# Relational graph layer with residual add and layer normalisation

A Trainium2 kernel in raw Bass, and a series of changes to it. Each change is traced through the code, then its result is given.

The kernel works through eight batches as 32 adjacency units: the sync queue loads them into eight slots, the Vector engine turns each into byte masks, the Tensor engine transposes them, and the Scalar engine expands them into `maskT` and sums each row. The Tensor engine multiplies the masks with `x` split into `x_hi` and `x_lo`, accumulating half a batch (for the last half, a quarter) per `h_ps` bank, and then projects the copied sums through the weight, with the bias added by a matmul over `bias_parts`. The Vector engine adds `x` and measures the rows, GpSimd computes scales and shifts, and the Vector and Scalar engines share the normalisation. The row sums show whether any adjacency value other than 0 or 1 occurs; only then does a fallback branch redo the work for all four relations. Semaphore counts written by hand order all buffers and slots.

## The reference

~~~python
import numpy as np
import jax
import jax.numpy as jnp
def _softmax(x, axis=-1):
    return jax.nn.softmax(x, axis=axis)
def _gelu(x):
    return jax.nn.gelu(x, approximate=True)
def _silu(x):
    return jax.nn.silu(x)
def _sigmoid(x):
    return jax.nn.sigmoid(x)
def _layernorm(x, axis=-1, eps=1e-05):
    m = jnp.mean(x, axis=axis, keepdims=True)
    v = jnp.var(x, axis=axis, keepdims=True)
    return (x - m) / jnp.sqrt(v + eps)
def _scatter_add(tgt, idx, src, axis=0):
    return tgt.at[idx].add(src)
def _segment_sum(src, seg, n):
    return jax.ops.segment_sum(src, seg, n)
kernel_name = 'mk_adj_resnorm_d1_adj_r2_f619af'
def setup_inputs(seed: int=0):
    np.random.seed(seed)
    _w = jnp.asarray
    def _rec_inputs():
        import jax
        import jax.numpy as jnp
        _gk = jax.random.key(seed)
        x = -0.0002928 + 1 * jax.random.normal(jax.random.fold_in(_gk, 1), (8, 1024, 128), jnp.float32)
        _w = (1.0 + jnp.arange(1024, dtype=jnp.float32)) ** (-0.5)
        _w = _w / _w.mean()
        _pij = jnp.clip(0.015625 * _w[:, None] * _w[None, :], 0.0, 1.0)
        _a = jax.random.uniform(jax.random.fold_in(_gk, 2), (8, 1024, 1024)) < _pij
        adj = _a.astype(jnp.int32)
        return (x, adj)
    x, adj = _rec_inputs()
    def _L0_gnn_setup():
        import jax, jax.numpy as jnp
        import numpy as np
        B, N, D_IN, D_OUT, R = (8, 1024, 128, 128, 4)
        key = jax.random.key(seed)
        k1, k2, k3, k4 = jax.random.split(key, 4)
        x = jax.random.normal(k1, (B, N, D_IN), dtype=jnp.float32)
        adj = jnp.zeros((1,), dtype=jnp.float32)
        relation = jax.random.randint(k2, (B, N, N), 0, R + 1, dtype=jnp.int32)
        weight = jax.random.normal(k3, (R, D_IN, D_OUT), dtype=jnp.float32) * 0.05
        bias = jax.random.normal(k4, (D_OUT,), dtype=jnp.float32) * 0.05
        return {'x': x, 'adj': adj, 'relation': relation, 'weight': weight, 'bias': bias}
    _L0_gnn_all = _L0_gnn_setup()
    _L0_gnn_in = {k: v for k, v in _L0_gnn_all.items() if k in ('adj', 'weight', 'bias')}
    del _L0_gnn_all
    return {'x': x, 'adj': adj, 'L0_gnn_adj': _L0_gnn_in['adj'], 'L0_gnn_weight': _L0_gnn_in['weight'], 'L0_gnn_bias': _L0_gnn_in['bias']}
def reference(x, adj, L0_gnn_adj, L0_gnn_weight, L0_gnn_bias):
    import jax
    import jax.numpy as jnp
    def _L0_gnn_ref(x, adj, relation, weight, bias):
        import jax, jax.numpy as jnp
        import numpy as np
        B, N, D_IN, D_OUT, R = (8, 1024, 128, 128, 4)
        rel_ids = jnp.arange(1, weight.shape[0] + 1, dtype=relation.dtype)
        masks = (relation[None] == rel_ids[:, None, None, None]).astype(x.dtype)
        h = jnp.einsum('rbnm,bmd->rbnd', masks, x)
        y = jnp.einsum('rbnd,rdo->bno', h, weight)
        return y + bias
    x = _layernorm(x + _L0_gnn_ref(x, L0_gnn_adj, adj, L0_gnn_weight, L0_gnn_bias), axis=-1)
    return x
_drawn_inputs = setup_inputs
def setup_inputs(seed=0):
    import zlib
    import numpy as np
    out = dict(_drawn_inputs(seed))
    spreads = {}
    factors = {}
    for name, (base, spread) in spreads.items():
        noise = np.random.default_rng([zlib.crc32(name.encode()), seed]).standard_normal(out[name].shape)
        drawn = base * np.exp(spread * noise) if base else spread * noise
        out[name] = jnp.asarray(drawn.astype(out[name].dtype))
    for name, factor in factors.items():
        out[name] = (out[name] * factor).astype(out[name].dtype)
    return out
~~~

## The kernel

This version passes the check below.

~~~python
import concourse.bass as bass
from concourse import mybir
from contextlib import ExitStack
WORD = 4
CH = 4
SET = 60.0
CAP = 2.0
FULL = 2048.5
TOP_BITS = 0xFFFFF000
def relational_layer(nc, x, adj, weight, bias, out):
    fp32, fp32r, bf16 = mybir.dt.float32, mybir.dt.float32r, mybir.dt.bfloat16
    code = mybir.dt.float8e5
    i32, u32, u8 = mybir.dt.int32, mybir.dt.uint32, mybir.dt.uint8
    ALU, ACT, AX = mybir.AluOpType, mybir.ActivationFunctionType, mybir.AxisListType
    B, N, D = x.shape
    R = weight.shape[0]
    P = 128
    TILES = N // P
    J = N // (WORD * P)
    O = TILES // CH
    OP = O * P
    HT = 2 * O
    UNITS = CH * B
    HALVES = 2 * B
    NADJ = 8
    NX = 4
    NMASK = 4
    NMT = 4
    NTOTAL = 3
    NBANK = 3
    NTP = 3
    NY = 2
    BANK = 512
    EPS = 1e-5
    LAST = B - 1
    PARTS = (0, 32, 64)
    x_p = x.rearrange("b (p t) d -> b p (t d)", p=P)
    out_p = out.rearrange("b (p t) d -> b p (t d)", p=P)
    adj_p = adj.rearrange("b (p c o) m -> b c p (o m)", p=P, c=CH)
    ctx = ExitStack()
    with ctx:
        def sb(name, shape, dt):
            return ctx.enter_context(nc.sbuf_tensor(name, shape, dt))
        def pb(name, shape, dt):
            return ctx.enter_context(nc.psum_tensor(name, shape, dt))
        def sem(name):
            return ctx.enter_context(nc.semaphore(name))
        adj_sb = sb("adj_sb", [P, NADJ, O * N], i32)
        mask = sb("mask", [P, NMASK, O * N], u8)
        maskT = sb("maskT", [P, NMT, J, WORD, OP], fp32r)
        counts = sb("counts", [P, UNITS], fp32)
        x_sb = sb("x_sb", [P, NX, TILES, D], fp32)
        x_top = sb("x_top", [P, TILES, D], u32)
        x_hi = sb("x_hi", [P, 2, TILES, D], fp32r)
        x_lo = sb("x_lo", [P, 2, TILES, D], fp32r)
        h_sb = sb("h_sb", [P, 2, HT, P], fp32)
        w_sb = sb("w_sb", [P, R, D], fp32)
        bias_rows = sb("bias_rows", [P, D], fp32)
        bias_rest = sb("bias_rest", [P, D], fp32)
        bias_fine = sb("bias_fine", [P, D], fp32)
        bias_parts = sb("bias_parts", [P, HT, D], bf16)
        spread = sb("spread", [P, P], bf16)
        identity = sb("identity", [P, P], fp32)
        ones = sb("ones", [P, P], fp32)
        power = sb("power", [P, TILES], fp32)
        total = sb("total", [P, NTOTAL, TILES, D], fp32)
        stats = sb("stats", [P, 2, TILES, 6], fp32)
        mean_var = sb("mean_var", [P, 2, TILES, 2], fp32)
        var_eps = sb("var_eps", [P, 2, TILES], fp32)
        minus_mean = sb("minus_mean", [P, 2, TILES], fp32)
        scale = sb("scale", [P, 2, TILES], fp32)
        shift = sb("shift", [P, 2, TILES], fp32)
        out_sb = sb("out_sb", [P, B, TILES, D], fp32)
        above = sb("above", [P, 2], fp32)
        warm = sb("warm", [P, BANK], bf16)
        scratch = sb("scratch", [P, R * CH + 2], fp32)
        act_scratch = sb("act_scratch", [P, R * CH + 1], fp32)
        flag = sb("flag", [1, 1], i32)
        h_all = adj_sb[:, CH:CH + 2].rearrange("d n w -> d (n w)").bitcast(fp32).rearrange(
            "d (r t p) -> d r t p", r=R, t=TILES)
        h_ps = pb("h_ps", [P, NBANK, BANK], fp32)
        y_ps = pb("y_ps", [P, NY, HT, D], fp32)
        tp_ps = pb("tp_ps", [P, NTP, BANK], fp32)
        weights_loaded = sem("weights_loaded")
        bias_cleared = sem("bias_cleared")
        bias_loaded = sem("bias_loaded")
        bias_split = sem("bias_split")
        const_set = sem("const_set")
        warm_set = sem("warm_set")
        scratch_set = sem("scratch_set")
        x_loaded = [sem(f"x_loaded{s}") for s in range(NX)]
        adj_loaded = [sem(f"adj_loaded{s}") for s in range(NADJ)]
        masked = sem("masked")
        turned = sem("turned")
        expanded = sem("expanded")
        topped = sem("topped")
        hi_made = sem("hi_made")
        lo_made = sem("lo_made")
        multiplied = sem("multiplied")
        h_copied = sem("h_copied")
        projected = sem("projected")
        added = sem("added")
        measured = sem("measured")
        aggregated = sem("aggregated")
        var_ready = sem("var_ready")
        negated = sem("negated")
        scaled = sem("scaled")
        shifted = sem("shifted")
        normed = sem("normed")
        act_normed = sem("act_normed")
        stored = sem("stored")
        flag_step = sem("flag_step")
        flag_counted = sem("flag_counted")
        flag_ready = sem("flag_ready")
        g_loaded = sem("g_loaded")
        g_topped = sem("g_topped")
        g_split = sem("g_split")
        g_masked = sem("g_masked")
        g_turned = sem("g_turned")
        g_expanded = sem("g_expanded")
        g_multiplied = sem("g_multiplied")
        g_h_copied = sem("g_h_copied")
        g_projected = sem("g_projected")
        g_added = sem("g_added")
        g_measured = sem("g_measured")
        g_aggregated = sem("g_aggregated")
        g_var_ready = sem("g_var_ready")
        g_scaled = sem("g_scaled")
        g_normed = sem("g_normed")
        g_stored = sem("g_stored")
        ALL = slice(0, TILES)
        HALF = [slice(0, HT), slice(HT, TILES)]
        QUARTER = [slice(c * O, (c + 1) * O) for c in range(CH)]
        def flat(tiles):
            return tiles.rearrange("p t d -> p (t d)")
        def upper(values):
            return values.bitcast(bf16).rearrange("p (d two) -> p two d", two=2)[:, 1, :]
        def load_adj(eng, b, ch, slot, done):
            eng.dma_start(adj_sb[:, slot], adj_p[b, ch]).then_inc(done, 16)
        def load_x(eng, b, slot, done):
            eng.dma_start(flat(x_sb[:, slot]), x_p[b]).then_inc(done, 16)
        def store(eng, b, place, tiles, done):
            eng.dma_start(out_p[b][:, tiles.start * D:tiles.stop * D], flat(out_sb[:, place, tiles])).then_inc(done, 16)
        def take_top(x_slot, done):
            nc.vector.tensor_scalar(flat(x_top[:, :]), flat(x_sb[:, x_slot]).bitcast(u32), TOP_BITS, None,
                                    ALU.bitwise_and).then_inc(done, 1)
        def take_lo(eng, x_slot, slot, done):
            eng.tensor_tensor(flat(x_lo[:, slot]), flat(x_sb[:, x_slot]), flat(x_top[:, :]).bitcast(fp32),
                              ALU.subtract).then_inc(done, 1)
        def turn_words(of, bank, done):
            words = of.bitcast(fp32).rearrange("p (o k j) -> p o j k", o=O, j=J)
            for j in range(J):
                for o in range(O):
                    place = (j * O + o) * P
                    last = nc.tensor.transpose(tp_ps[:, bank, place:place + P], words[:, o, j], identity[:, :])
            last.then_inc(done, 1)
        def turned_codes(bank):
            return tp_ps[:, bank].bitcast(code).rearrange("k (j q e) -> k j e q", j=J, e=WORD)
        def part_products(part, slot, places, bank, first, last_part):
            n = (places.stop - places.start) * OP
            for t in range(TILES):
                last = nc.tensor.matmul(h_ps[:, bank, 0:n], (x_hi, x_lo)[part][:, slot, t, :],
                                        maskT[:, places, t // WORD, t % WORD, :],
                                        start=(first and t == 0), stop=(last_part and t == TILES - 1))
            return last
        def spread_bias(y, tiles):
            n = tiles.stop - tiles.start
            nc.tensor.matmul(y[:, 0:n, :], spread[:, :], bias_parts[:, 0:n, :], start=True, stop=False)
        def project(h_of, y, relations, tiles, done, by):
            for n, s in enumerate(range(tiles.start, tiles.stop)):
                for r in range(relations):
                    last = nc.tensor.matmul(y[:, n, :], h_of(r)[:, s], w_sb[:, r, :], start=False,
                                            stop=(r == relations - 1 and s == tiles.stop - 1))
            last.then_inc(done, by)
        def measure_rows(slot, place, tiles, done, by):
            for s in range(tiles.start, tiles.stop):
                last = nc.vector.bn_stats(stats[:, slot, s, :], total[:, place, s, :])
            last.then_inc(done, by)
        def aggregate_rows(slot, tiles, done, by):
            for s in range(tiles.start, tiles.stop):
                last = nc.vector.bn_aggr(mean_var[:, slot, s, :], stats[:, slot, s, :])
            last.then_inc(done, by)
        def lift_variance(slot, tiles, done, by):
            nc.vector.tensor_scalar(var_eps[:, slot, tiles], mean_var[:, slot, tiles, 1], EPS, None, ALU.add).then_inc(done, by)
        def row_scales(slot, tiles, done, by):
            nc.gpsimd.tensor_tensor(scale[:, slot, tiles], var_eps[:, slot, tiles], power[:, tiles], ALU.pow).then_inc(done, by)
        def normalize(b, slot, place, tiles, done, by):
            for s in tiles:
                last = nc.vector.tensor_scalar(out_sb[:, b, s, :], total[:, place, s, :], mean_var[:, slot, s, 0:1],
                                               scale[:, slot, s:s + 1], ALU.subtract, ALU.mult)
            last.then_inc(done, by)
        block = ctx.enter_context(nc.Block())
        @block.sync
        def _(sp):
            def load_unit(u):
                if u >= NADJ:
                    sp.wait_ge(masked, u - NADJ + 1)
                load_adj(sp, u // CH, u % CH, u % NADJ, adj_loaded[u % NADJ])
            def load_batch(b):
                if b >= NX:
                    sp.wait_ge(added, CH * (b - NX + 1))
                load_x(sp, b, b % NX, x_loaded[b % NX])
            load_unit(0)
            load_batch(0)
            load_unit(1)
            sp.wait_ge(bias_cleared, 1)
            for q in PARTS:
                sp.dma_start(bias_rows[q:q + 1, :], bias.unsqueeze(0)).then_inc(bias_loaded, 16)
            sp.dma_start(w_sb[:, 0, :], weight[0]).then_inc(weights_loaded, 16)
            for u in range(2, UNITS):
                load_unit(u)
                if u % CH == 1 and u // CH + 1 < B:
                    load_batch(u // CH + 1)
                if u == 3:
                    load_batch(1)
            for b in range(LAST):
                sp.wait_ge(normed, CH * (b + 1))
                sp.wait_ge(act_normed, CH * (b + 1))
                store(sp, b, b, ALL, stored)
            sp.wait_ge(normed, CH * LAST + 2)
            sp.wait_ge(act_normed, CH * LAST + 2)
            store(sp, LAST, LAST, HALF[0], stored)
            for c in range(2):
                sp.wait_ge(normed, CH * LAST + 3 + c)
                sp.wait_ge(act_normed, CH * LAST + 3)
                store(sp, LAST, LAST, QUARTER[2 + c], stored)
            sp.wait_ge(flag_ready, 1)
            again = sp.value_load(flag[0:1, 0:1], min_val=0, max_val=P)
            sp.wait_ge(stored, 16 * (LAST + 3))
            with sp.If(again > 0):
                sp.dma_start(w_sb[:, 1:R, :], weight[1:R].rearrange("r d o -> d r o")).then_inc(weights_loaded, 16)
                sp.sem_inc(g_stored, 16)
                with sp.Fori(0, B) as b:
                    sp.wait_ge(g_stored, 16 * (b + 1))
                    load_x(sp, b, 0, g_loaded)
                    for ch in range(CH):
                        load_adj(sp, b, ch, ch, g_loaded)
                    sp.wait_ge(g_normed, b + 1)
                    store(sp, b, 0, ALL, g_stored)
                sp.wait_ge(g_stored, 16 * (B + 1))
            sp.end_ifs()
        @block.gpsimd
        def _(pool):
            nc.gpsimd.memset(warm[:, :], 0.0).then_inc(warm_set, 1)
            nc.gpsimd.memset(bias_rows[:, :], 0.0).then_inc(bias_cleared, 1)
            nc.gpsimd.memset(ones[:, :], 1.0).then_inc(const_set, 1)
            pool.wait_ge(const_set, 1)
            nc.gpsimd.affine_select(identity[:, :], ones[:, :], [[-1, P]], ALU.is_equal, 0.0, base=0,
                                    channel_multiplier=1).then_inc(const_set, 1)
            nc.gpsimd.memset(power[:, :], -0.5).then_inc(const_set, 1)
            nc.gpsimd.memset(spread[:, :], 1.0).then_inc(const_set, 1)
            nc.gpsimd.memset(bias_parts[:, :, :], 0.0).then_inc(bias_split, 1)
            def split_bias():
                pool.wait_ge(bias_loaded, 16 * len(PARTS))
                nc.gpsimd.tensor_tensor(bias_rest[:, :], bias_rows[:, :], upper(bias_rows[:, :]),
                                        ALU.subtract).then_inc(bias_split, 1)
                pool.wait_ge(bias_split, 2)
                nc.gpsimd.tensor_tensor(bias_fine[:, :], bias_rest[:, :], upper(bias_rest[:, :]),
                                        ALU.subtract).then_inc(bias_split, 1)
            def hi(b):
                pool.wait_ge(topped, b + 1)
                if b >= 2:
                    pool.wait_ge(multiplied, CH * (b - 1))
                nc.gpsimd.tensor_copy(flat(x_hi[:, b % 2]), flat(x_top[:, :]).bitcast(fp32)).then_inc(hi_made, 1)
            def lo(b):
                take_lo(nc.gpsimd, b % NX, b % 2, lo_made)
            def scales(b, tiles, count, by):
                pool.wait_ge(var_ready, count)
                if b >= 2:
                    pool.wait_ge(normed, CH * (b - 1))
                    pool.wait_ge(act_normed, CH * (b - 1))
                nc.gpsimd.tensor_scalar(minus_mean[:, b % 2, tiles], mean_var[:, b % 2, tiles, 0], -1.0, 0.0,
                                        ALU.mult, ALU.add).then_inc(negated, by)
                row_scales(b % 2, tiles, scaled, by)
                pool.wait_ge(scaled, count)
                pool.wait_ge(negated, count)
                nc.gpsimd.tensor_tensor(shift[:, b % 2, tiles], minus_mean[:, b % 2, tiles], scale[:, b % 2, tiles],
                                        ALU.mult).then_inc(shifted, by)
            def scales_half(hf):
                scales(hf // 2, HALF[hf % 2], 2 * (hf + 1), 2)
            split_bias()
            for b in range(B):
                if b + 1 < B:
                    hi(b + 1)
                if b >= 1:
                    scales_half(2 * b - 1)
                if b + 1 < B:
                    lo(b + 1)
                scales_half(2 * b)
            scales(LAST, QUARTER[2], 2 * (HALVES - 1) + 1, 1)
            pool.wait_ge(var_ready, 2 * HALVES)
            row_scales(LAST % 2, QUARTER[3], scaled, 1)
            pool.wait_ge(flag_ready, 1)
            again = pool.value_load(flag[0:1, 0:1], min_val=0, max_val=P)
            with pool.If(again > 0):
                with pool.Fori(0, B) as b:
                    pool.wait_ge(g_topped, b + 1)
                    take_lo(nc.gpsimd, 0, 0, g_split)
                    nc.gpsimd.tensor_copy(flat(x_hi[:, 0]), flat(x_top[:, :]).bitcast(fp32)).then_inc(g_split, 1)
                    pool.wait_ge(g_var_ready, b + 1)
                    row_scales(0, ALL, g_scaled, 1)
            pool.end_ifs()
        @block.scalar
        def _(act):
            def expand(u):
                act.wait_ge(turned, u + 1)
                if u >= NMT:
                    act.wait_ge(multiplied, u - NMT + 1)
                nc.scalar.activation(maskT[:, u % NMT], turned_codes(u % NTP), ACT.Copy,
                                     accum_out=counts[:, u:u + 1]).then_inc(expanded, 1)
            def copy_half(hf):
                act.wait_ge(multiplied, 2 * (hf + 1))
                if hf >= 2:
                    act.wait_ge(projected, 2 * (hf - 1))
                nc.scalar.activation(h_sb[:, hf % 2].rearrange("d t p -> d (t p)"), h_ps[:, hf % NBANK],
                                     ACT.Copy).then_inc(h_copied, 2)
            def copy_quarter(hf, c):
                act.wait_ge(multiplied, 2 * hf + c + 1)
                act.wait_ge(projected, 2 * (hf - 1))
                nc.scalar.activation(h_sb[:, hf % 2, QUARTER[c]].rearrange("d t p -> d (t p)"),
                                     h_ps[:, (hf + c) % NBANK, 0:OP], ACT.Copy).then_inc(h_copied, 1)
            def finish(b, tiles, count, by):
                act.wait_ge(shifted, count)
                for s in tiles:
                    last = nc.scalar.activation(out_sb[:, b, s, :], total[:, b % NTOTAL, s, :], ACT.Identity,
                                                bias=shift[:, b % 2, s:s + 1], scale=scale[:, b % 2, s:s + 1])
                last.then_inc(act_normed, by)
            def finish_half(hf):
                finish(hf // 2, range(HT * (hf % 2) + 1, HT * (hf % 2) + HT, O), 2 * (hf + 1), 2)
            expand(0)
            act.wait_ge(topped, 1)
            nc.scalar.activation(flat(x_hi[:, 0]), flat(x_top[:, :]).bitcast(fp32), ACT.Copy).then_inc(hi_made, 1)
            expand(1)
            for hf in range(HALVES - 1):
                if hf >= 1:
                    copy_half(hf - 1)
                expand(2 * hf + 2)
                expand(2 * hf + 3)
                if hf >= 2:
                    finish_half(hf - 2)
            copy_half(HALVES - 2)
            finish_half(HALVES - 3)
            copy_quarter(HALVES - 1, 0)
            copy_quarter(HALVES - 1, 1)
            finish_half(HALVES - 2)
            finish(LAST, (HT + 1,), 2 * (HALVES - 1) + 1, 1)
            act.wait_ge(scratch_set, 1)
            act.wait_ge(flag_ready, 1)
            again = act.value_load(flag[0:1, 0:1], min_val=0, max_val=P)
            with act.If(again > 0):
                with act.Fori(0, B) as b:
                    for r in range(R):
                        for half in range(2):
                            for ch in (2 * half, 2 * half + 1):
                                k = CH * R * b + CH * r + ch
                                act.wait_ge(g_turned, k + 1)
                                if r > 0:
                                    act.wait_ge(g_multiplied, 2 * R * b + 2 * r + half - 1)
                                nc.scalar.copy(act_scratch[:, CH * r + ch + 1:CH * r + ch + 2], act_scratch[:, 0:1])
                                nc.scalar.activation(maskT[:, ch], turned_codes(ch % NTP), ACT.Copy).then_inc(g_expanded, 1)
                            act.wait_ge(g_multiplied, 2 * R * b + 2 * r + half + 1)
                            nc.scalar.copy(h_all[:, r, HALF[half]].rearrange("d t p -> d (t p)"),
                                           h_ps[:, half]).then_inc(g_h_copied, 1)
            act.end_ifs()
        @block.vector
        def _(dve):
            nc.vector.memset(act_scratch[:, :], 0.0).then_inc(scratch_set, 1)
            def convert(u):
                dve.wait_ge(adj_loaded[u % NADJ], 16 * (u // NADJ + 1))
                if u >= NMASK:
                    dve.wait_ge(turned, u - NMASK + 1)
                nc.vector.tensor_scalar(mask[:, u % NMASK], adj_sb[:, u % NADJ].bitcast(u32), CAP, SET,
                                        ALU.min, ALU.mult).then_inc(masked, 1)
            def top(b):
                dve.wait_ge(x_loaded[b % NX], 16 * (b // NX + 1))
                if b >= 1:
                    dve.wait_ge(hi_made, b)
                    dve.wait_ge(lo_made, b)
                take_top(b % NX, topped)
            def add(b, y, tiles, count, by):
                dve.wait_ge(projected, count)
                if b >= NTOTAL:
                    dve.wait_ge(act_normed, CH * (b - NTOTAL + 1))
                nc.vector.tensor_tensor(total[:, b % NTOTAL, tiles], y, x_sb[:, b % NX, tiles], ALU.add).then_inc(added, by)
            def measure(b, tiles, count, by):
                dve.wait_ge(added, count)
                measure_rows(b % 2, b % NTOTAL, tiles, measured, by)
            def variances(b, tiles, count, by):
                dve.wait_ge(measured, count)
                aggregate_rows(b % 2, tiles, aggregated, by)
                dve.wait_ge(aggregated, count)
                lift_variance(b % 2, tiles, var_ready, by)
            def finish(b, tiles, count, by):
                dve.wait_ge(scaled, count)
                normalize(b, b % 2, b % NTOTAL, tiles, normed, by)
            def add_half(hf):
                add(hf // 2, y_ps[:, hf % NY], HALF[hf % 2], 2 * (hf + 1), 2)
            def measure_half(hf):
                if hf >= 4:
                    dve.wait_ge(shifted, 2 * (hf - 3))
                measure(hf // 2, HALF[hf % 2], 2 * (hf + 1), 2)
                variances(hf // 2, HALF[hf % 2], 2 * (hf + 1), 2)
            def finish_half(hf):
                finish(hf // 2, range(HT * (hf % 2), HT * (hf % 2) + HT, O), 2 * (hf + 1), 2)
            def add_quarter(c):
                add(LAST, y_ps[:, (1 + c) % NY, 0:O], QUARTER[2 + c], 2 * (HALVES - 1) + c + 1, 1)
            def measure_quarter(c):
                count = 2 * (HALVES - 1) + c + 1
                measure(LAST, QUARTER[2 + c], count, 1)
                variances(LAST, QUARTER[2 + c], count, 1)
            def finish_quarter(c, tiles):
                finish(LAST, tiles, 2 * (HALVES - 1) + c + 1, 1)
            def find_others():
                dve.wait_ge(expanded, UNITS)
                nc.vector.reduce_max(above[:, 0:1], counts[:, :], AX.X).then_inc(flag_step, 1)
                dve.wait_ge(flag_step, 1)
                nc.vector.tensor_scalar(above[:, 1:2], above[:, 0:1], FULL, None, ALU.is_gt).then_inc(flag_step, 1)
            def place_bias():
                dve.wait_ge(bias_split, 3)
                for q, part in zip(PARTS, (bias_rows, bias_rest, bias_fine)):
                    last = nc.vector.tensor_copy(bias_parts[q:q + 1], upper(part[q:q + 1, :]).unsqueeze(1).to_broadcast(
                        [1, HT, D]))
                last.then_inc(bias_split, 1)
            convert(0)
            top(0)
            convert(1)
            dve.wait_ge(topped, 1)
            take_lo(nc.vector, 0, 0, lo_made)
            convert(2)
            place_bias()
            convert(3)
            convert(4)
            for hf in range(HALVES - 1):
                for u in (2 * hf + 5, 2 * hf + 6):
                    if u < UNITS:
                        convert(u)
                if hf % 2 == 0 and hf // 2 + 1 < B:
                    top(hf // 2 + 1)
                if hf >= 1:
                    add_half(hf - 1)
                    measure_half(hf - 1)
                if hf >= 2:
                    finish_half(hf - 2)
            add_half(HALVES - 2)
            measure_half(HALVES - 2)
            finish_half(HALVES - 3)
            find_others()
            add_quarter(0)
            measure_quarter(0)
            finish_half(HALVES - 2)
            add_quarter(1)
            measure_quarter(1)
            finish_quarter(0, (HT,))
            finish_quarter(1, (HT + O, HT + O + 1))
            dve.wait_ge(flag_counted, 1)
            nc.vector.tensor_copy(flag[:, :], tp_ps[0:1, 0, 0:1]).then_inc(flag_ready, 1)
            dve.wait_ge(flag_ready, 1)
            again = dve.value_load(flag[0:1, 0:1], min_val=0, max_val=P)
            with dve.If(again > 0):
                with dve.Fori(0, B) as b:
                    dve.wait_ge(g_loaded, 16 * (1 + CH) * (b + 1))
                    nc.vector.memset(scratch[:, 0:1], 0.0)
                    take_top(0, g_topped)
                    for r in range(R):
                        for ch in range(CH):
                            if r > 0:
                                dve.wait_ge(g_turned, CH * R * b + CH * r + ch - CH + 1)
                                nc.vector.memset(scratch[:, CH * r + ch:CH * r + ch + 1], 0.0)
                            nc.vector.tensor_scalar(mask[:, ch], adj_sb[:, ch], float(r + 1), SET, ALU.is_equal,
                                                    ALU.mult).then_inc(g_masked, 1)
                    dve.wait_ge(g_projected, 2 * (b + 1))
                    for half in range(2):
                        last = nc.vector.tensor_tensor(total[:, 0, HALF[half]], y_ps[:, half], x_sb[:, 0, HALF[half]], ALU.add)
                    last.then_inc(g_added, 1)
                    dve.wait_ge(g_added, b + 1)
                    measure_rows(0, 0, ALL, g_measured, 1)
                    dve.wait_ge(g_measured, b + 1)
                    nc.vector.memset(scratch[:, R * CH:R * CH + 1], 0.0)
                    aggregate_rows(0, ALL, g_aggregated, 1)
                    dve.wait_ge(g_aggregated, b + 1)
                    lift_variance(0, ALL, g_var_ready, 1)
                    dve.wait_ge(g_scaled, b + 1)
                    normalize(0, 0, 0, range(TILES), g_normed, 1)
            dve.end_ifs()
        @block.tensor
        def _(pe):
            def turn(u):
                pe.wait_ge(masked, u + 1)
                if u >= NTP:
                    pe.wait_ge(expanded, u - NTP + 1)
                turn_words(mask[:, u % NMASK], u % NTP, turned)
            def project_half(hf):
                if hf >= NY:
                    pe.wait_ge(added, 2 * (hf - NY + 1))
                spread_bias(y_ps[:, hf % NY], HALF[0])
                pe.wait_ge(h_copied, 2 * (hf + 1))
                project(lambda r: h_sb[:, hf % 2], y_ps[:, hf % NY], 1, HALF[0], projected, 2)
            def project_quarter(hf, c):
                pe.wait_ge(added, 2 * (hf - 1 + c))
                spread_bias(y_ps[:, (1 + c) % NY], QUARTER[0])
                pe.wait_ge(h_copied, 2 * hf + c + 1)
                project(lambda r: h_sb[:, hf % 2], y_ps[:, (1 + c) % NY], 1, QUARTER[c], projected, 1)
            def hi_products(hf):
                b = hf // 2
                place = 2 * hf % NMT
                pe.wait_ge(expanded, 2 * hf + 2)
                pe.wait_ge(hi_made, b + 1)
                if hf >= NBANK:
                    pe.wait_ge(h_copied, 2 * (hf - NBANK + 1))
                part_products(0, b % 2, slice(place, place + 2), hf % NBANK, True, False)
            def lo_products(hf):
                b = hf // 2
                place = 2 * hf % NMT
                pe.wait_ge(lo_made, b + 1)
                part_products(1, b % 2, slice(place, place + 2), hf % NBANK, False, True).then_inc(multiplied, 2)
            def products_quarter(hf, c):
                b = hf // 2
                place = (2 * hf + c) % NMT
                pe.wait_ge(expanded, 2 * hf + c + 1)
                part_products(0, b % 2, slice(place, place + 1), (hf + c) % NBANK, True, False)
                part_products(1, b % 2, slice(place, place + 1), (hf + c) % NBANK, False, True).then_inc(multiplied, 1)
            def keep_warm(times):
                for _ in range(times):
                    nc.tensor.matmul(h_ps[:, NBANK - 1, :], warm[:, 0:P], warm[:, :], start=True, stop=True)
            pe.wait_ge(warm_set, 1)
            keep_warm(12)
            pe.wait_ge(const_set, 4)
            turn(0)
            turn(1)
            turn(2)
            for hf in range(HALVES - 1):
                if 2 * hf + 3 < UNITS:
                    turn(2 * hf + 3)
                hi_products(hf)
                if 2 * hf + 4 < UNITS:
                    turn(2 * hf + 4)
                if hf == 1:
                    pe.wait_ge(weights_loaded, 16)
                    pe.wait_ge(bias_split, 4)
                if hf >= 1:
                    project_half(hf - 1)
                lo_products(hf)
            products_quarter(HALVES - 1, 0)
            project_half(HALVES - 2)
            products_quarter(HALVES - 1, 1)
            project_quarter(HALVES - 1, 0)
            pe.wait_ge(flag_step, 2)
            nc.tensor.matmul(tp_ps[0:1, 0, 0:1], above[:, 1:2], ones[:, 0:1], start=True, stop=True).then_inc(flag_counted, 1)
            project_quarter(HALVES - 1, 1)
            pe.wait_ge(flag_ready, 1)
            again = pe.value_load(flag[0:1, 0:1], min_val=0, max_val=P)
            with pe.If(again > 0):
                pe.wait_ge(weights_loaded, 32)
                with pe.Fori(0, B) as b:
                    for r in range(R):
                        for half in range(2):
                            for ch in (2 * half, 2 * half + 1):
                                k = CH * R * b + CH * r + ch
                                pe.wait_ge(g_masked, k + 1)
                                if ch >= NTP:
                                    pe.wait_ge(g_expanded, k - NTP + 1)
                                elif r > 0:
                                    pe.wait_ge(g_expanded, k - ch)
                                turn_words(mask[:, ch], ch % NTP, g_turned)
                            pe.wait_ge(g_split, 2 * (b + 1))
                            pe.wait_ge(g_expanded, CH * R * b + CH * r + 2 * half + 2)
                            if r > 0:
                                pe.wait_ge(g_h_copied, 2 * R * b + 2 * r + half - 1)
                            part_products(0, 0, slice(2 * half, 2 * half + 2), half, True, False)
                            part_products(1, 0, slice(2 * half, 2 * half + 2), half, False, True).then_inc(g_multiplied, 1)
                    pe.wait_ge(g_h_copied, 2 * R * (b + 1))
                    for half in range(2):
                        spread_bias(y_ps[:, half], HALF[0])
                        project(lambda r: h_all[:, r], y_ps[:, half], R, HALF[half], g_projected, 1)
            pe.end_ifs()
_INS = ['x', 'adj', 'L0_gnn_weight', 'L0_gnn_bias']
def kernel(**inputs):
    import numpy as _np
    import concourse.bacc as _bacc
    from concourse import mybir as _mybir
    from concourse.bass_utils import run_bass_kernel_spmd as _run
    nc = _bacc.Bacc("TRN2", target_bir_lowering=False, num_devices=1)
    arrays, args = {}, []
    for name in _INS:
        a = _np.ascontiguousarray(inputs[name])
        arrays[f"in_{name}_dram"] = a
        args.append(nc.dram_tensor(f"in_{name}_dram", a.shape, _mybir.dt.from_np(a.dtype), kind="ExternalInput").ap())
    x = inputs['x']
    out = nc.dram_tensor("out_0_dram", x.shape, _mybir.dt.from_np(_np.dtype(x.dtype)), kind="ExternalOutput").ap()
    relational_layer(nc, *args, out)
    r = _run(nc, [arrays], core_ids=[0])
    return r.results[0]["out_0_dram"]
~~~

## The check

Each version is built for the chip and then run in the instruction-level simulator with its race detector on. The run must end, and the outputs must be finite and agree with the reference within bounds. A version can fail by a data race (a PSUM bank conflict among them), a semaphore race, a deadlock, NaN or inf, wrong values, a read of memory that it has not written, or a refusal by the build. The simulator fills memory that was never written with NaN and refuses most reads of bytes that still belong to an earlier tile.

## Change 1, to the kernel above

~~~diff
--- before.py
+++ after.py
@@ -23,7 +23,7 @@
     UNITS = CH * B
     HALVES = 2 * B
     NADJ = 8
-    NX = 4
+    NX = 3
     NMASK = 4
     NMT = 4
     NTOTAL = 3
@@ -73,8 +73,8 @@
         out_sb = sb("out_sb", [P, B, TILES, D], fp32)
         above = sb("above", [P, 2], fp32)
         warm = sb("warm", [P, BANK], bf16)
-        scratch = sb("scratch", [P, R * CH + 2], fp32)
-        act_scratch = sb("act_scratch", [P, R * CH + 1], fp32)
+        scratch = sb("scratch", [P, 1], fp32)
+        act_scratch = sb("act_scratch", [P, 2], fp32)
         flag = sb("flag", [1, 1], i32)
         h_all = adj_sb[:, CH:CH + 2].rearrange("d n w -> d (n w)").bitcast(fp32).rearrange(
             "d (r t p) -> d r t p", r=R, t=TILES)
@@ -257,6 +257,11 @@
                 pool.wait_ge(bias_split, 2)
                 nc.gpsimd.tensor_tensor(bias_fine[:, :], bias_rest[:, :], upper(bias_rest[:, :]),
                                         ALU.subtract).then_inc(bias_split, 1)
+                pool.wait_ge(bias_split, 3)
+                for q, part in zip(PARTS, (bias_rows, bias_rest, bias_fine)):
+                    last = nc.gpsimd.tensor_copy(bias_parts[q:q + 1], upper(part[q:q + 1, :]).unsqueeze(1).to_broadcast(
+                        [1, HT, D]))
+                last.then_inc(bias_split, 1)
             def hi(b):
                 pool.wait_ge(topped, b + 1)
                 if b >= 2:
@@ -356,7 +361,7 @@
                                 act.wait_ge(g_turned, k + 1)
                                 if r > 0:
                                     act.wait_ge(g_multiplied, 2 * R * b + 2 * r + half - 1)
-                                nc.scalar.copy(act_scratch[:, CH * r + ch + 1:CH * r + ch + 2], act_scratch[:, 0:1])
+                                nc.scalar.copy(act_scratch[:, 1:2], act_scratch[:, 0:1])
                                 nc.scalar.activation(maskT[:, ch], turned_codes(ch % NTP), ACT.Copy).then_inc(g_expanded, 1)
                             act.wait_ge(g_multiplied, 2 * R * b + 2 * r + half + 1)
                             nc.scalar.copy(h_all[:, r, HALF[half]].rearrange("d t p -> d (t p)"),
@@ -415,21 +420,11 @@
                 nc.vector.reduce_max(above[:, 0:1], counts[:, :], AX.X).then_inc(flag_step, 1)
                 dve.wait_ge(flag_step, 1)
                 nc.vector.tensor_scalar(above[:, 1:2], above[:, 0:1], FULL, None, ALU.is_gt).then_inc(flag_step, 1)
-            def place_bias():
-                dve.wait_ge(bias_split, 3)
-                for q, part in zip(PARTS, (bias_rows, bias_rest, bias_fine)):
-                    last = nc.vector.tensor_copy(bias_parts[q:q + 1], upper(part[q:q + 1, :]).unsqueeze(1).to_broadcast(
-                        [1, HT, D]))
-                last.then_inc(bias_split, 1)
             convert(0)
             top(0)
-            convert(1)
-            dve.wait_ge(topped, 1)
             take_lo(nc.vector, 0, 0, lo_made)
-            convert(2)
-            place_bias()
-            convert(3)
-            convert(4)
+            for u in range(1, 5):
+                convert(u)
             for hf in range(HALVES - 1):
                 for u in (2 * hf + 5, 2 * hf + 6):
                     if u < UNITS:
@@ -459,13 +454,13 @@
             with dve.If(again > 0):
                 with dve.Fori(0, B) as b:
                     dve.wait_ge(g_loaded, 16 * (1 + CH) * (b + 1))
-                    nc.vector.memset(scratch[:, 0:1], 0.0)
+                    nc.vector.memset(scratch[:, :], 0.0)
                     take_top(0, g_topped)
                     for r in range(R):
                         for ch in range(CH):
                             if r > 0:
                                 dve.wait_ge(g_turned, CH * R * b + CH * r + ch - CH + 1)
-                                nc.vector.memset(scratch[:, CH * r + ch:CH * r + ch + 1], 0.0)
+                                nc.vector.memset(scratch[:, :], 0.0)
                             nc.vector.tensor_scalar(mask[:, ch], adj_sb[:, ch], float(r + 1), SET, ALU.is_equal,
                                                     ALU.mult).then_inc(g_masked, 1)
                     dve.wait_ge(g_projected, 2 * (b + 1))
@@ -475,7 +470,7 @@
                     dve.wait_ge(g_added, b + 1)
                     measure_rows(0, 0, ALL, g_measured, 1)
                     dve.wait_ge(g_measured, b + 1)
-                    nc.vector.memset(scratch[:, R * CH:R * CH + 1], 0.0)
+                    nc.vector.memset(scratch[:, :], 0.0)
                     aggregate_rows(0, ALL, g_aggregated, 1)
                     dve.wait_ge(g_aggregated, b + 1)
                     lift_variance(0, ALL, g_var_ready, 1)
~~~

It cuts `NX` to 3, shrinks `scratch` and `act_scratch`, moves the `bias_parts` copies to GpSimd, and drops the `topped` wait before the first `take_lo`. Two things are to be checked: whether `load_batch`'s wait on `added` can always be met without the adjacency units queued behind it, and whether `take_lo` on the Vector engine reads `x_top` only after `take_top` has completed.

`load_batch(3)` stands in the sync queue after `load_unit(9)` and, with three slots, waits for `added` 4. `add_half(0)` gives 2. The other 2 come from `add_half(1)`, which the Vector engine issues at `hf = 2` after `convert(10)`. That call needs `adj_loaded[2]` at 32, and `load_unit(10)` is queued behind `load_batch(3)`. The wait can never be met, but the circle closes only when the Vector engine reaches `convert(10)`.

`take_top` in `top(0)` writes all 1024 columns of `x_top`. The next Vector instruction is now `take_lo(nc.vector, 0, 0, lo_made)`, which reads those columns with no wait on `topped` in between. The Trainium skill's page on VectorE states that the flush between two Vector instructions does not make a same-engine read-after-write safe, so this read races with the write.

The race stands before `convert(1)`, hence before the circle. The new GpSimd copies at partitions 32 and 64 have no wait before the full-width copy in `hi(1)`; that fault also comes later, since `hi(1)` needs `top(1)`.

Verdict: it fails with a data race.

Result: the version failed with a data race.

~~~text
RaceCondition: Single-core race (core 0)
READ(x_top) without proper synchronization with prior op WRITE(x_top) which is DVE instruction #3, but this READ is only synchronized with DVE instructions through #0.
Prior Instruction I-756 : DVE TensorScalarPtr wait:S[x_loaded0]>=16 out=[dt.uint32@x_top_set:[[1024, 128], [1, 1024]]] in=[dt.uint32@x_sb_set:[[3072, 128], [1, 1024]], 4294963200] op0=AluOpType.bitwise_and reverse0=False op1=AluOpType.bypass reverse1=False apply_transpose=False is_tensor_scalar_addr=False is_scalar_tensor_tensor=False is_tensor_tensor_scan=False negate_second_output=False  update:S[topped]++1
[cut]
~~~

## Change 2, to the kernel above

~~~diff
--- before.py
+++ after.py
@@ -513,12 +513,15 @@
                 place = 2 * hf % NMT
                 pe.wait_ge(lo_made, b + 1)
                 part_products(1, b % 2, slice(place, place + 2), hf % NBANK, False, True).then_inc(multiplied, 2)
-            def products_quarter(hf, c):
-                b = hf // 2
+            def hi_quarter(hf, c):
                 place = (2 * hf + c) % NMT
                 pe.wait_ge(expanded, 2 * hf + c + 1)
-                part_products(0, b % 2, slice(place, place + 1), (hf + c) % NBANK, True, False)
-                part_products(1, b % 2, slice(place, place + 1), (hf + c) % NBANK, False, True).then_inc(multiplied, 1)
+                pe.wait_ge(hi_made, hf // 2 + 1)
+                part_products(0, hf // 2 % 2, slice(place, place + 1), (hf + c) % NBANK, True, False)
+            def lo_quarter(hf, c):
+                place = (2 * hf + c) % NMT
+                pe.wait_ge(lo_made, hf // 2 + 1)
+                part_products(1, hf // 2 % 2, slice(place, place + 1), (hf + c) % NBANK, False, True).then_inc(multiplied, 1)
             def keep_warm(times):
                 for _ in range(times):
                     nc.tensor.matmul(h_ps[:, NBANK - 1, :], warm[:, 0:P], warm[:, :], start=True, stop=True)
@@ -526,26 +529,39 @@
             keep_warm(12)
             pe.wait_ge(const_set, 4)
             turn(0)
+            keep_warm(8)
+            hi_quarter(0, 0)
             turn(1)
+            lo_quarter(0, 0)
             turn(2)
-            for hf in range(HALVES - 1):
+            hi_quarter(0, 1)
+            lo_quarter(0, 1)
+            turn(3)
+            pe.wait_ge(weights_loaded, 16)
+            pe.wait_ge(bias_split, 4)
+            project_half(0)
+            keep_warm(4)
+            hi_products(1)
+            turn(4)
+            lo_products(1)
+            turn(5)
+            turn(6)
+            for hf in range(2, HALVES - 1):
+                hi_products(hf)
                 if 2 * hf + 3 < UNITS:
                     turn(2 * hf + 3)
-                hi_products(hf)
+                project_half(hf - 1)
+                lo_products(hf)
                 if 2 * hf + 4 < UNITS:
                     turn(2 * hf + 4)
-                if hf == 1:
-                    pe.wait_ge(weights_loaded, 16)
-                    pe.wait_ge(bias_split, 4)
-                if hf >= 1:
-                    project_half(hf - 1)
-                lo_products(hf)
-            products_quarter(HALVES - 1, 0)
+            hi_quarter(HALVES - 1, 0)
             project_half(HALVES - 2)
-            products_quarter(HALVES - 1, 1)
-            project_quarter(HALVES - 1, 0)
+            lo_quarter(HALVES - 1, 0)
+            hi_quarter(HALVES - 1, 1)
             pe.wait_ge(flag_step, 2)
             nc.tensor.matmul(tp_ps[0:1, 0, 0:1], above[:, 1:2], ones[:, 0:1], start=True, stop=True).then_inc(flag_counted, 1)
+            project_quarter(HALVES - 1, 0)
+            lo_quarter(HALVES - 1, 1)
             project_quarter(HALVES - 1, 1)
             pe.wait_ge(flag_ready, 1)
             again = pe.value_load(flag[0:1, 0:1], min_val=0, max_val=P)
~~~

It splits the first half's products into quarters, reorders turns, products and projections on the Tensor engine, and moves the flag matmul earlier. Two things are to be checked: whether `copy_half(0)` finds every column it reads from `h_ps` bank 0 written with the first half's sums, and whether the new order of waits on `expanded`, `h_copied` and `flag_step` closes no cycle.

`hi_quarter(0, 0)` and `lo_quarter(0, 0)` pass a slice of one place, so `n` is 256 and they write `h_ps[:, 0, 0:256]`. The pair with `c` = 1 uses bank `(hf + c) % NBANK` = 1 and writes columns 0 to 255 there. `keep_warm` writes bank 2 only. The two lo groups raise `multiplied` to 2, which is what `copy_half(0)` waits for, and it then reads all 512 columns of `h_ps[:, 0]`. Columns 256 to 511 of bank 0 have no writer before that, so the copy reads unwritten PSUM.

A second fault is that `hi_products(1)` starts a new sum in bank 1 over the second quarter, which nobody copied. It stands behind `project_half(0)`, whose wait for `h_copied` 2 needs `copy_half(0)`, so the bad read is met first.

The waits close no circle. `turn(3)` precedes `project_half(0)`, so the Scalar engine can finish `expand(3)` and reach `copy_half(0)`. Near the end, `flag_step` 2 needs `expanded` 32 and `projected` 30, and the Tensor work for both stands ahead of that wait.

Verdict: it reads memory that it has not written, or goes out of bounds.

Result: the version read memory that it had not written, or went out of bounds.

~~~text
RuntimeError: Attempt to read data for psum tensor h_ps (id: 1) accessed memory that's partially uninitialized
~~~

## Change 3, to the kernel above

~~~diff
--- before.py
+++ after.py
@@ -73,8 +73,8 @@
         out_sb = sb("out_sb", [P, B, TILES, D], fp32)
         above = sb("above", [P, 2], fp32)
         warm = sb("warm", [P, BANK], bf16)
-        scratch = sb("scratch", [P, R * CH + 2], fp32)
-        act_scratch = sb("act_scratch", [P, R * CH + 1], fp32)
+        scratch = sb("scratch", [P, 1], fp32)
+        act_scratch = sb("act_scratch", [P, 2], fp32)
         flag = sb("flag", [1, 1], i32)
         h_all = adj_sb[:, CH:CH + 2].rearrange("d n w -> d (n w)").bitcast(fp32).rearrange(
             "d (r t p) -> d r t p", r=R, t=TILES)
@@ -344,7 +344,6 @@
             copy_quarter(HALVES - 1, 1)
             finish_half(HALVES - 2)
             finish(LAST, (HT + 1,), 2 * (HALVES - 1) + 1, 1)
-            act.wait_ge(scratch_set, 1)
             act.wait_ge(flag_ready, 1)
             again = act.value_load(flag[0:1, 0:1], min_val=0, max_val=P)
             with act.If(again > 0):
@@ -356,7 +355,7 @@
                                 act.wait_ge(g_turned, k + 1)
                                 if r > 0:
                                     act.wait_ge(g_multiplied, 2 * R * b + 2 * r + half - 1)
-                                nc.scalar.copy(act_scratch[:, CH * r + ch + 1:CH * r + ch + 2], act_scratch[:, 0:1])
+                                nc.scalar.copy(act_scratch[:, 1:2], act_scratch[:, 0:1])
                                 nc.scalar.activation(maskT[:, ch], turned_codes(ch % NTP), ACT.Copy).then_inc(g_expanded, 1)
                             act.wait_ge(g_multiplied, 2 * R * b + 2 * r + half + 1)
                             nc.scalar.copy(h_all[:, r, HALF[half]].rearrange("d t p -> d (t p)"),
@@ -459,13 +458,13 @@
             with dve.If(again > 0):
                 with dve.Fori(0, B) as b:
                     dve.wait_ge(g_loaded, 16 * (1 + CH) * (b + 1))
-                    nc.vector.memset(scratch[:, 0:1], 0.0)
+                    nc.vector.memset(scratch[:, :], 0.0)
                     take_top(0, g_topped)
                     for r in range(R):
                         for ch in range(CH):
                             if r > 0:
                                 dve.wait_ge(g_turned, CH * R * b + CH * r + ch - CH + 1)
-                                nc.vector.memset(scratch[:, CH * r + ch:CH * r + ch + 1], 0.0)
+                                nc.vector.memset(scratch[:, :], 0.0)
                             nc.vector.tensor_scalar(mask[:, ch], adj_sb[:, ch], float(r + 1), SET, ALU.is_equal,
                                                     ALU.mult).then_inc(g_masked, 1)
                     dve.wait_ge(g_projected, 2 * (b + 1))
@@ -475,7 +474,7 @@
                     dve.wait_ge(g_added, b + 1)
                     measure_rows(0, 0, ALL, g_measured, 1)
                     dve.wait_ge(g_measured, b + 1)
-                    nc.vector.memset(scratch[:, R * CH:R * CH + 1], 0.0)
+                    nc.vector.memset(scratch[:, :], 0.0)
                     aggregate_rows(0, ALL, g_aggregated, 1)
                     dve.wait_ge(g_aggregated, b + 1)
                     lift_variance(0, ALL, g_var_ready, 1)
~~~

It shrinks `scratch` to one column and `act_scratch` to two, points the fallback loops at those columns, and removes the Scalar engine's wait on `scratch_set`. Two things are to be checked: whether the memset of `act_scratch` is still ordered before any read of it that runs, and whether the repeated writes to the same `scratch` bytes are free of a race on every path that runs.

`nc.vector.memset(act_scratch[:, :], 0.0)` is the first Vector instruction. The only read of `act_scratch` is the `nc.scalar.copy` inside the branch, behind `act.wait_ge(flag_ready, 1)`. That increment sits on the Vector copy into `flag`, with all the Vector work of the main path between the memset and it. The Vector queue is strictly first in, first out, and the increment fires on completion, so `flag_ready` 1 implies that the memset is done. The copy reads column 0 and writes column 1, both inside `[P, 2]`.

All writes to `scratch` are memsets in the Vector engine's branch, and nothing reads it. `adj` is a boolean cast to int32, so `convert` stores 0 or 60, and byte 60 read as `float8e5` is 1.0. `expand` sums 2 x 4 x 256 = 2048 elements per row, so no count exceeds 2048, which is below `FULL` = 2048.5. Column 1 of `above` is 0 everywhere, the flag matmul gives 0, and `again > 0` is false. The overlapping memsets therefore never run here.

Verdict: it passes the check.

Result: the version passed the check.

## Change 4, on top of change 3

~~~diff
--- before.py
+++ after.py
@@ -257,6 +257,11 @@
                 pool.wait_ge(bias_split, 2)
                 nc.gpsimd.tensor_tensor(bias_fine[:, :], bias_rest[:, :], upper(bias_rest[:, :]),
                                         ALU.subtract).then_inc(bias_split, 1)
+                pool.wait_ge(bias_split, 3)
+                for q, part in zip(PARTS, (bias_rows, bias_rest, bias_fine)):
+                    last = nc.gpsimd.tensor_copy(bias_parts[q:q + 1], upper(part[q:q + 1, :]).unsqueeze(1).to_broadcast(
+                        [1, HT, D]))
+                last.then_inc(bias_split, 1)
             def hi(b):
                 pool.wait_ge(topped, b + 1)
                 if b >= 2:
@@ -344,6 +349,7 @@
             copy_quarter(HALVES - 1, 1)
             finish_half(HALVES - 2)
             finish(LAST, (HT + 1,), 2 * (HALVES - 1) + 1, 1)
+            act.wait_ge(scratch_set, 1)
             act.wait_ge(flag_ready, 1)
             again = act.value_load(flag[0:1, 0:1], min_val=0, max_val=P)
             with act.If(again > 0):
~~~

It adds copies into `bias_parts` at the end of `split_bias` on GpSimd, keeping the Vector engine's `place_bias`, and restores the Scalar engine's wait on `scratch_set`. Two things are to be checked: whether the writes to `bias_parts` by `split_bias` and `place_bias` are ordered against each other, and whether `bias_split` reaching 4 means that every write `spread_bias` depends on has landed.

`pool.wait_ge(bias_split, 3)` and `dve.wait_ge(bias_split, 3)` are released by the same increment, the one on the `bias_fine` subtraction. GpSimd then copies into rows 0, 32 and 64 of `bias_parts`, and `place_bias` copies into the same three rows, 512 elements each. Neither engine waits for the other's copies, so already at row 0 the two writes are unordered, which is a race. Both store the same bytes, so on a chip this collision alone would change no value.

`bias_split` now receives five increments: one from the memset, two from the subtractions, and one from each engine's third copy. The Tensor engine's wait for 4 passes while one engine may still be writing. That fault is met later, since `hi_products(1)` ahead of it needs `expanded` 4 and so `convert(3)`, which follows `place_bias`.

The GpSimd copies at partitions 32 and 64 also have no wait before the full-width copy in `hi(1)`. That too comes later, because `hi(1)` needs `top(1)`, issued after `place_bias`.

Verdict: it fails with a data race.

Result: the version failed with a data race.

~~~text
RaceCondition: Single-core race (core 0)
WRITE(bias_parts) without proper synchronization with prior op WRITE(bias_parts) which is Pool instruction #15, but this WRITE is only synchronized with Pool instructions through #14.
Prior Instruction I-227 :  PL TensorCopy wait:S[bias_split]>=3 out=[dt.bfloat16@bias_parts_set:[[512, 1], [1, 512]]] in=[dt.bfloat16@bias_rows_set+1:[[256, 1], [0, 4], [2, 128]]] 
Current Instruction I-763 : DVE TensorCopy wait:S[bias_split]>=3 out=[dt.bfloat16@bias_parts_set:[[512, 1], [1, 512]]] in=[dt.bfloat16@bias_rows_set+1:[[256, 1], [0, 4], [2, 128]]] 
Prior Instruction Traceback:
  File
~~~

## Change 5, on top of change 3

~~~diff
--- before.py
+++ after.py
@@ -23,7 +23,7 @@
     UNITS = CH * B
     HALVES = 2 * B
     NADJ = 8
-    NX = 4
+    NX = 3
     NMASK = 4
     NMT = 4
     NTOTAL = 3
@@ -344,6 +344,7 @@
             copy_quarter(HALVES - 1, 1)
             finish_half(HALVES - 2)
             finish(LAST, (HT + 1,), 2 * (HALVES - 1) + 1, 1)
+            act.wait_ge(scratch_set, 1)
             act.wait_ge(flag_ready, 1)
             again = act.value_load(flag[0:1, 0:1], min_val=0, max_val=P)
             with act.If(again > 0):
~~~

It lowers `NX` from 4 to 3, so `x_sb` and `x_loaded` have three slots, and restores the Scalar engine's wait on `scratch_set`. Two things are to be checked: whether `load_batch`'s wait on `added` can be met before the Vector engine needs units that the sync queue issues after it, and whether that `added` count covers every reader of the reused `x_sb` slot.

`load_batch(3)` follows `load_unit(9)` in the sync queue, and `load_unit(10)` follows `load_batch(3)`. With `NX` = 3 the condition `b >= NX` holds for batch 3, so the queue waits for `added` to reach 4 * (3 - 3 + 1) = 4. The Vector engine raises `added` to 2 with `add_half(0)` at `hf = 1`. At `hf = 2` it first issues `convert(9)` and `convert(10)`, and only then `add_half(1)`, which would give 4.

`convert(10)` waits for `adj_loaded[2]` at 16 * (10 // 8 + 1) = 32. Unit 2 has given 16, and the other 16 come from `load_unit(10)`. So the sync queue waits for `add_half(1)`, that waits behind `convert(10)`, and that waits for a load behind the sync queue's own wait. The circle is closed.

The count itself would protect the slot. `added` 4 means both halves of batch 0 are added; each add needs `projected`, which needs `multiplied`, which needs `lo_made`, so `take_top`, `take_lo` and the adds have all read the slot. The restored wait on `scratch_set` is met by the first Vector memset.

Verdict: it deadlocks.

Result: the version deadlocked.

~~~text
DeadlockException: Deadlock detected!
simulate(): machine quiescent with 7 timeline(s) still parked — deadlock:
  Core 0: SP waits for DVE, DVE waits for SP.
  The program has branches, so an instruction said to be still to come may never run.
  Core 0: SP is stuck at I-73 (DMACopy, kernel.py:141): added (Sem127) is 2 and must be >= 4. DVE I-809 (TensorTensor, kernel.py:384) would add 2, but comes 5 instructions after I-802, where DVE is stuck; 15 more instructions would add to it.
  Core 0: DVE is stuck at I-802 (EventSemaphore, just before kernel.py:372): adj_loaded2 (Sem112) is 16 and must be >= 32. SP I-75 (DMACopy, kernel.py:139) would add 16, but comes 1 instruction after I-73, where SP is stuck; 2 more instructions would add to it.
[cut]
~~~

## Change 6, on top of change 3

~~~diff
--- before.py
+++ after.py
@@ -23,7 +23,7 @@
     UNITS = CH * B
     HALVES = 2 * B
     NADJ = 8
-    NX = 4
+    NX = 3
     NMASK = 4
     NMT = 4
     NTOTAL = 3
@@ -257,6 +257,11 @@
                 pool.wait_ge(bias_split, 2)
                 nc.gpsimd.tensor_tensor(bias_fine[:, :], bias_rest[:, :], upper(bias_rest[:, :]),
                                         ALU.subtract).then_inc(bias_split, 1)
+                pool.wait_ge(bias_split, 3)
+                for q, part in zip(PARTS, (bias_rows, bias_rest, bias_fine)):
+                    last = nc.gpsimd.tensor_copy(bias_parts[q:q + 1], upper(part[q:q + 1, :]).unsqueeze(1).to_broadcast(
+                        [1, HT, D]))
+                last.then_inc(bias_split, 1)
             def hi(b):
                 pool.wait_ge(topped, b + 1)
                 if b >= 2:
@@ -344,6 +349,7 @@
             copy_quarter(HALVES - 1, 1)
             finish_half(HALVES - 2)
             finish(LAST, (HT + 1,), 2 * (HALVES - 1) + 1, 1)
+            act.wait_ge(scratch_set, 1)
             act.wait_ge(flag_ready, 1)
             again = act.value_load(flag[0:1, 0:1], min_val=0, max_val=P)
             with act.If(again > 0):
~~~

It lowers `NX` to 3, adds `bias_parts` copies to `split_bias` beside the existing `place_bias`, and restores the wait on `scratch_set`. Two things are to be checked: whether `load_batch`'s wait on `added` can be met without adjacency units queued behind it, and whether the two engines' writes to `bias_parts` are ordered with each other and before the reads released by `bias_split`.

With `NX` = 3, `load_batch(3)` waits for `added` 4 and holds back `load_unit(10)`. The second pair of counts comes from `add_half(1)`, behind `convert(10)` in the Vector queue, and `convert(10)` needs `adj_loaded[2]` at 32, half of it from `load_unit(10)`. This is a circle, closed once the Vector engine arrives at `convert(10)` at `hf = 2`.

`place_bias` runs much earlier, between `convert(2)` and `convert(3)`. Its `dve.wait_ge(bias_split, 3)` and the new `pool.wait_ge(bias_split, 3)` are met by one increment, and both engines then write rows 0, 32 and 64 of `bias_parts`. No line orders the Vector write of row 0 after the GpSimd write, so they race before the circle can close. The bytes are equal, so this collision alone would not alter a value on a chip.

The reads are not covered either: `bias_split` goes to 5, and the Tensor engine's 4 leaves one engine's copies open. GpSimd's copies at 32 and 64 also lack a wait before `hi(1)`. Both faults are met after `place_bias`, through `convert(3)` and `top(1)`.

Verdict: it fails with a data race.

Result: the version failed with a data race.

~~~text
RaceCondition: Single-core race (core 0)
WRITE(bias_parts) without proper synchronization with prior op WRITE(bias_parts) which is Pool instruction #15, but this WRITE is only synchronized with Pool instructions through #14.
Prior Instruction I-228 :  PL TensorCopy wait:S[bias_split]>=3 out=[dt.bfloat16@bias_parts_set:[[512, 1], [1, 512]]] in=[dt.bfloat16@bias_rows_set+1:[[256, 1], [0, 4], [2, 128]]] 
Current Instruction I-764 : DVE TensorCopy wait:S[bias_split]>=3 out=[dt.bfloat16@bias_parts_set:[[512, 1], [1, 512]]] in=[dt.bfloat16@bias_rows_set+1:[[256, 1], [0, 4], [2, 128]]] 
Prior Instruction Traceback:
  File
~~~
